# A change to a kernel

A Trainium2 kernel in raw Bass. Each change is traced through the code before it is run; then its result is given, and at the end why.

## The inputs

From the reference program:

~~~python
kernel_name = 'mk_gnn_resnorm_d4_gnn_r32_eda0b3'
~~~

The reference program's inputs, by name, type and shape:

~~~text
x: float32 [3125, 64]
src: int32 [100000]
dst: int32 [100000]
edge_attr_16: float32 [100000, 16]
edge_attr_64: float32 [100000, 64]
edge_attr_9: float32 [100000, 9]
edge_type_64: int32 [100000]
edge_weight1: float32 [100000, 1]
L0_gnn_W_l: float32 [64, 64]
L0_gnn_b_l: float32 [64]
L0_gnn_W_r: float32 [64, 64]
L0_gnn_b_r: float32 [64]
L0_gnn_W_e: float32 [16, 64]
L0_gnn_att: float32 [4, 16]
L0_gnn_bias: float32 [64]
L0_gnn_gamma: float32 [64]
L0_gnn_beta: float32 [64]
L1_gnn_Wq: float32 [64, 128]
L1_gnn_Cqk: float32 [64, 9, 128]
L1_gnn_Cv: float32 [64, 9, 128]
L1_gnn_k_w1: float32 [64, 64]
L1_gnn_k_b1: float32 [64]
L1_gnn_k_w2: float32 [64, 128]
L1_gnn_k_b2: float32 [128]
L1_gnn_v_w1: float32 [64, 64]
L1_gnn_v_b1: float32 [64]
L1_gnn_v_w2: float32 [64, 128]
L1_gnn_v_b2: float32 [128]
L1_gnn_W_out: float32 [128, 64]
L1_gnn_W_self: float32 [64, 64]
L1_gnn_gamma: float32 [64]
L1_gnn_beta: float32 [64]
L2_gnn_Wq: float32 [64, 64]
L2_gnn_bq: float32 [64]
L2_gnn_Wk: float32 [64, 64]
L2_gnn_bk: float32 [64]
L2_gnn_Wv: float32 [64, 64]
L2_gnn_bv: float32 [64]
L2_gnn_Wo: float32 [64, 64]
L2_gnn_bo: float32 [64]
L2_gnn_Wf: float32 [64, 64]
L2_gnn_bf: float32 [64]
L2_gnn_gamma: float32 [64]
L2_gnn_beta: float32 [64]
L3_gnn_basis: float32 [64, 64, 64]
L3_gnn_comp: float32 [64, 64]
L3_gnn_bias: float32 [64]
L3_gnn_res_w: float32 [64, 64]
L3_gnn_res_b: float32 [64]
L3_gnn_gamma: float32 [64]
L3_gnn_beta: float32 [64]
~~~

## The kernel

This version passes the check below. Parts that the changes do not touch are left out, as marked.

~~~python
import concourse.bass as bass
from concourse import mybir
from contextlib import ExitStack
F32 = mybir.dt.float32
I32 = mybir.dt.int32
BF16 = mybir.dt.bfloat16
F32R = mybir.dt.float32r
ALU = mybir.AluOpType
ACT = mybir.ActivationFunctionType
AX = mybir.AxisListType
NODES, EDGES, D = 3125, 100000, 64
P = 128
K = 25
NP = NODES // K
NPAD = P * K
C = 8
J = 784
NCH = J // C
# ... lines 19 to 21 left out
CH = 16
HEADS = [4, 8, 4, 4]
SUMS = [68, 136, 68, 64]
ROW = [s + h for s, h in zip(SUMS, HEADS)]
# ... lines 26 to 39 left out
def graph_kernel(nc, x, dst_shifted, src, ea16t, ea64t, ea9t, etype, ew, w64, we8, cfix, w1, w2, b1, b2, wout, vecs, basis,
# ... lines 41 to 47 left out
    kv_tab, q2_tab = dram("kv_tab", [NPAD, 128]), dram("q2_tab", [NPAD, 64])
# ... lines 49 to 60 left out
    with top:
        def sb(name, shape, dt=F32, ctx=top):
            return ctx.enter_context(nc.sbuf_tensor(unique(name), shape, dt))
# ... lines 64 to 67 left out
        WO_T = sb("WO_T", [P, 64])
        RESW_T = sb("RESW_T", [64, 64])
        COMP_T = sb("COMP_T", [64, 64])
        IDENT = sb("IDENT", [P, P])
# ... lines 72 to 80 left out
        SC = [sb(f"SC{b}", [P, max(ROW), 1 + C]) for b in range(2)]
# ... lines 82 to 87 left out
        def phase_semaphore(name):
            sem = nc.alloc_semaphore(unique(name))
# ... lines 90 to 97 left out
        class Steps:
            def __init__(self, eng, sem, base=0):
                self.eng, self.sem, self.base, self.n = eng, sem, base, 0
            def do(self, ins):
                ins.then_inc(self.sem, 1)
                self.n += 1
                return ins
            def wait(self, back=0):
                self.eng.wait_ge(self.sem, self.base + (self.n - back))
            def then(self, ins):
                self.do(ins)
                self.wait()
        def chunks(eng, step, peeled=2):
# ... lines 111 to 117 left out
        def all_chunks(step):
            for t in range(NCH):
                step(t, t // 2, t % 2, t == 0, t == NCH - 1)
        def wait(eng, sem, value):
            if not isinstance(value, int) or value > 0:
                eng.wait_ge(sem, value)
                if eng is nc.sync and not isinstance(value, int):
                    eng.sem_inc(parked, 1)
# ... lines 126 to 141 left out
        with ExitStack() as ctx:
# ... lines 143 to 165 left out
            with nc.Block() as block:
                @block.sync
                def _(sp):
# ... lines 169 to 178 left out
                    sp.dma_start(VEC[:, :], vecs.to_broadcast([P, V_ALL])).then_inc(loaded, 16)
# ... lines 180 to 198 left out
                def _(pool):
                    nc.gpsimd.memset(ONES[:, :], 1.0).then_inc(consts, 1)
                    nc.gpsimd.memset(IDENT[:, :], 0.0).then_inc(consts, 1)
                    nc.gpsimd.iota(TH[:, :], [[1, KT]], base=0, channel_multiplier=K).then_inc(consts, 1)
                    pool.wait_ge(consts, 3)
                    nc.gpsimd.affine_select(out=IDENT[:, :], in_=IDENT[:, :], compare_op=ALU.not_equal, fill=1.0,
                                            base=0, pattern=[[-1, P]], channel_multiplier=1).then_inc(consts, 1)
# ... lines 206 to 277 left out
                def _(pe):
                    pe.wait_ge(diagonal, 1)
                    nc.tensor.matmul(FB[:, 0:SEGS], ONES[:, :], FD[:, :, :].rearrange("p q c -> p (q c)"),
                                     start=True, stop=True).then_inc(firsts_out, 1)
                    pe.wait_ge(loaded, 64)
                    nc.tensor.transpose(PR[0][0:64, 0:64], wcol("res_w"), IDENT[0:64, 0:64]).then_inc(tposed, 1)
                    nc.tensor.transpose(PR[1][0:64, 0:64], wcol("comp"), IDENT[0:64, 0:64]).then_inc(tposed, 1)
        def project(weights, n_out, biases, tables, keep, spread_at=None, spread_tab=spread, width=64, relations=None):
            per = 512 // n_out
            units = [(k, min(per, K - k)) for k in range(0, K, per)]
            with ExitStack() as ctx:
# ... lines 289 to 306 left out
                with nc.Block() as block:
# ... lines 308 to 336 left out
                    def _(act):
                        for g, (k0, m) in enumerate(GROUPS):
                            act.wait_ge(t_done, g + 1)
                            nc.scalar.activation(XT[:, k0 * P:(k0 + m) * P], PT[g % 2][0:64, 0:m * P], ACT.Copy)\
                              .then_inc(t_copied, 1)
                        if relations is not None:
                            for g in range(8):
                                act.wait_ge(rel_w, g + 1)
                                nc.scalar.activation(whi_all[:, :, 8 * g:8 * g + 8],
                                                     PW[g % 2][:, :].rearrange("i (o r) -> i r o", o=8), ACT.Copy)\
                                  .then_inc(rel_hi, 1)
                    @block.vector
                    def _(v):
                        if doubles:
                            nc.vector.tensor_copy(XD[:, :, :], X[:, :, :].rearrange("p k f -> p (k f)").unsqueeze(2)
                                                  .to_broadcast([P, K * D, 2])).then_inc(doubled, 1)
                        for u, (k0, m) in enumerate(units):
                            v.wait_ge(m_done, u + 1)
                            nc.vector.tensor_tensor(
                                TAB[:, k0:k0 + m, :],
                                PO[u % 4][:, 0:m * n_out].rearrange("p (k n) -> p k n", k=m),
                                biases.unsqueeze(1).to_broadcast([P, m, n_out]), ALU.add).then_inc(m_copied, 1)
# ... lines 359 to 370 left out
                    def _(pool):
                        if spread_at is not None:
                            pool.wait_ge(spread_zeroed, 16 * BLANKS)
                            for k in range(K):
                                pool.wait_ge(m_copied, k // per + 1)
                                pool.indirect_dma_start(
                                    out=spread_tab, in_=TAB[:, k, spread_at:spread_at + width], in_offset=None,
                                    out_offset=bass.IndirectOffsetOnAxis(ap=START_AT[:, k:k + 1], axis=0),
                                    bounds_check=EPAD - 1, oob_is_err=False).then_inc(scattered, 16)
                            pool.wait_ge(scattered, 16 * K)
# ... lines 381 to 400 left out
        def project_relations(WHI, WLO):
            with ExitStack() as ctx:
# ... lines 403 to 418 left out
                with nc.Block() as block:
                    @block.gpsimd
                    def _(pool):
                        for k0, m in GROUPS[1:]:
                            nc.gpsimd.tensor_copy(XX[:, k0:k0 + m, 0, :], X[:, k0:k0 + m, :]).then_inc(doubled, 1)
                            nc.gpsimd.tensor_copy(XX[:, k0:k0 + m, 1, :], X[:, k0:k0 + m, :]).then_inc(doubled, 1)
# ... lines 425 to 486 left out
                    def _(v):
# ... lines 488 to 506 left out
                        for r in range(4):
                            m = min(8 * r + 8, K) - 8 * r
                            v.wait_ge(res_done, r + 1)
                            nc.vector.tensor_tensor(
                                KEEP[:, 8 * r:8 * r + m, :], PT[r % 2][:, 0:m * 64].rearrange("p (k n) -> p k n", k=m),
                                vec("res_b").unsqueeze(1).to_broadcast([P, m, 64]), ALU.add).then_inc(res_copied, 1)
# ... lines 513 to 516 left out
                    def _(sp):
                        for k in range(K):
                            sp.wait_ge(act_copied, 4 * k + 4)
                            sp.wait_ge(dve_copied, 4 * k + 4)
                            sp.dma_start(rel_v[k, :, :], YS[k % 2][:, :]).then_inc(stored[k % 2], 16)
                        sp.wait_ge(stored[0], 16 * ((K + 1) // 2))
                        sp.wait_ge(stored[1], 16 * (K // 2))
        def row_view(tab, t):
            return tab.rearrange("(p j) f -> p j f", j=J)[:, bass.ds(t * C, C), :]
        def before(n, b):
            return n - (1 - b)
        class Edges:
            def __init__(self, ctx, layer, tables, indices):
                self.layer, self.tables, self.indices = layer, tables, indices
                self.H, self.R = HEADS[layer], SUMS[layer]
                self.FE = self.H * CH
                self.weights = self.R > self.FE
# ... lines 534 to 539 stand in the diff
                self.G = [self.pair(f"G{g}", [P, C, w]) for g, (_, w, _) in enumerate(tables)]
                if layer == 0:
                    turns = ctx.enter_context(nc.psum_tensor(unique("TURNS"), [P, 1024], F32))
                    rows_of = lambda n: turns[:, 0:n * (1 + C)].rearrange("p (r j) -> p r j", j=1 + C)
                    self.MSG, self.XI = rows_of(R), [rows_of(64)] * 2
                else:
                    self.MSG = (self.wide("MSG", R) if layer > 1 else sb("MSG", [P, R, 1 + C], F32, ctx))
                if layer == 1:
                    decays = ctx.enter_context(nc.psum_tensor(unique("DECAYS"), [P, 1024], F32))
                    self.DEC = [decays[:, 0:112 * (1 + C)].rearrange("p (r j) -> p r j", j=1 + C),
                                sb("DEC_REST", [P, R - 112, 1 + C], F32, ctx)]
                else:
                    self.DEC = self.pair("DEC", [P, R, 1 + C])
                self.OUT = self.pair("OUT", [P, C, R + H])
                if layer != 2:
                    self.EX = self.pair("EX", [P, 2, H, C])
                self.ARG = sb("ARG", [P, 2, H, C], F32, ctx)
                self.LG = sb("LG", [P, H, 1 + C], F32, ctx)
                self.BR = sb("BR", [P, H, 1 + C], F32, ctx)
                if layer != 1:
                    self.T1 = sb("T1", [P, C, self.FE], F32, ctx)
                self.idx_in, self.attr_in, self.stored = (
                    [self.sem(f"{name}{b}") for b in range(2)] for name in ("idx_in", "attr_in", "stored"))
                self.rows_in = [[self.sem(f"rows{g}_in{b}") for b in range(2)] for g in range(len(tables))]
                self.ready, self.a_steps, self.b_steps = self.sem("ready"), self.sem("a_steps"), self.sem("b_steps")
# ... lines 565 to 577 stand in the diff
                                   .rearrange("p (a h j) -> p a h j", a=2, h=H) for b in range(2)]
                    self.HOLD = self.pair("HOLD", [P, 64, 1 + C]) if layer == 0 else self.DEC
                    self.FIRST = sb("FIRST", [P, 64], F32, ctx)
# ... lines 581 to 587 stand in the diff
                return [sb(f"{name}{b}", shape, dt, self.ctx) for b in range(2)]
            def wide(self, name, rows):
                two_banks = self.ctx.enter_context(nc.psum_tensor(unique(name), [P, 1024], F32))
                return two_banks[:, 0:rows * (1 + C)].rearrange("p (r j) -> p r j", j=1 + C)
            def bank(self, name):
                return self.ctx.enter_context(nc.psum_tensor(unique(name), [P, 512], F32))
            def constants(self, eng):
                fills = [(SC[1][:, 0:self.R, :], 0.0), (self.MS[1], NEG), (self.BR[:, :, :], NEG)]
                if self.running_max:
                    fills += [(self.LG[:, :, 0:1], NEG)]
# ... lines 598 to 600 left out
                fills += [(self.OUT[b][:, :, self.R:], 0.0) for b in range(2)]
# ... lines 602 to 604 left out
            def first_rows(self, pool, table):
                pool.indirect_dma_start(out=self.FIRST[:, :], out_offset=None, in_=table,
                                        in_offset=bass.IndirectOffsetOnAxis(ap=FIRST_DST[:, 0:1], axis=0))\
                    .then_inc(self.first_in, 16)
            def load_spread(self, sp, t, n, b, first):
                if not first:
                    wait(sp, self.raw_turned, t - 1)
                sp.dma_start(self.RAW[b][:, :, :], row_view(spread, t)).then_inc(self.raw_in[b], 16)
# ... lines 613 to 628 stand in the diff
                    self.same_factors(act, t, b, first)
                else:
                    nc.scalar.activation(self.HOLD[b][:, :, 1:1 + C],
                                         SAME[:, bass.ds(t * C, C)].unsqueeze(1).to_broadcast([P, 64, C]),
# ... lines 633 to 644 stand in the diff
                    wait(v, self.held, t + 1)
                flat = lambda ap: ap.rearrange("p f j -> p (f j)")
                nc.vector.tensor_tensor_scan(flat(self.XE[b][:, :, :]), flat(self.HOLD[b][:, 0:64, :]),
                                             flat(self.XI[b][:, :, :]), 0.0, ALU.mult, ALU.add)\
                    .then_inc(self.expanded, 1)
                wait(v, self.expanded, t + 1)
            def gathers(self, pool):
                def step(t, n, b, first, last):
                    wait(pool, self.idx_in[b], (n + 1) * (16 * len(self.indices)))
                    if not first:
                        if self.layer == 0:
                            wait(pool, self.weighted, t - 1)
# ... lines 657 to 663 stand in the diff
                                in_offset=bass.IndirectOffsetOnAxis(ap=self.IDX[which][b][:, c:c + 1], axis=0),
                            ).then_inc(self.rows_in[g][b], 16)
                chunks(pool, step)
# ... lines 667 to 673 stand in the diff
            def maxima(self, v, st, t, n, b, first):
                nc_v, H, MS = nc.vector, self.H, self.MS
                st.wait()
# ... lines 677 to 680 left out
                st.then(nc_v.tensor_tensor_scan(flat(MS[b][:, 0:H, :]), flat(self.BR[:, :, :]),
                                                flat(self.LG[:, :, :]), 0.0, ALU.add, ALU.max))
                if not first:
                    wait(v, self.exps_ready, t)
                st.do(nc_v.tensor_tensor(self.ARG[:, 0, :, :], MS[b][:, 0:H, 0:C], MS[b][:, 0:H, 1:1 + C],
                                         ALU.subtract))
                st.then(nc_v.tensor_tensor(self.ARG[:, 1, :, :], self.LG[:, :, 1:1 + C], MS[b][:, 0:H, 1:1 + C],
                                           ALU.subtract))
                nc_v.tensor_tensor(self.ARG[:, 0, :, :], self.ARG[:, 0, :, :], self.BR[:, :, 1:1 + C], ALU.add)\
# ... lines 690 to 699 stand in the diff
                        self.MSG[:, 0:FE, 1:1 + C].rearrange("p (h c) j -> p h c j", c=CH),
                        rows.rearrange("p j (h c) -> p h c j", c=CH), w, ALU.mult)
                    if self.layer == 0:
# ... lines 703 to 713 stand in the diff
                flat = lambda ap: ap.rearrange("p r j -> p (r j)")
                nc.vector.tensor_tensor_scan(flat(SC[b][:, 0:R, :]), flat(self.DEC[b][:, :, :]),
                                             flat(self.MSG[:, :, :]), 0.0, ALU.mult, ALU.add)\
                    .then_inc(self.scanned, 1)
                wait(v, self.scanned, t + 1)
            def carry_maxima(self, act, t, b):
                nc.scalar.activation(self.LG[:, :, 0:1], self.MS[b][:, :, C:C + 1], ACT.Copy)\
                  .then_inc(self.max_carried, 1)
            def n_decays(self):
# ... lines 723 to 728 stand in the diff
                    wait(act, self.scanned, t - 1)
                if self.running_max:
                    nc.scalar.activation(self.EX[b][:, :, :, :], self.ARG[:, :, :, :], ACT.Exp)\
                      .then_inc(self.exps_ready, 1)
                    if self.layer == 1:
                        return
                    wait(act, self.exps_ready, t + 1)
                    decay = self.EX[b][:, 0, :, :]
                    nc.scalar.activation(self.DEC[b][:, 0:FE, 1:1 + C].rearrange("p (h c) j -> p h c j", c=CH),
                                         decay.unsqueeze(2).to_broadcast([P, H, CH, C]), ACT.Copy)\
                      .then_inc(self.decays_ready, 1)
                    nc.scalar.activation(self.DEC[b][:, FE:R, 1:1 + C], decay, ACT.Copy)\
# ... lines 741 to 748 stand in the diff
                if not first:
                    wait(act, self.scanned, t - 1)
                act.sem_inc(parked, 1)
                nc.scalar.activation(self.DEC[b][:, :, 1:1 + C],
                                     SAME[:, bass.ds(t * C, C)].unsqueeze(1).to_broadcast([P, self.R, C]),
                                     ACT.Copy)\
                  .then_inc(self.decays_ready, 1)
            def store_rows(self, act, t, n, b, early):
                R, H = self.R, self.H
                wait(act, self.scanned, t + 1)
                if not early:
                    wait(act, self.stored[b], n * 16)
                WD = R + H if self.running_max else R
                nc.scalar.activation(self.OUT[b][:, :, 0:WD], SC[b][:, 0:WD, 1:1 + C].rearrange("p r j -> p j r"),
                                     ACT.Copy).then_inc(self.copied_out, 1)
# ... lines 764 to 766 left out
            def drain_stores(self, act):
                for b in range(2):
                    wait(act, self.stored[b], NCH // 2 * 16)
        def edges_0(src_ap):
            with ExitStack() as ctx:
# ... lines 772 to 792 left out
                with nc.Block() as block:
                    @block.sync
                    def _(sp):
# ... lines 796 to 808 left out
                        def step(t, n, b, first, last):
# ... lines 810 to 835 left out
                        for b in range(2):
                            wait(sp, wkv_stored[b], NCH // 2 * 16)
                        wait(sp, spread_q_zeroed, NCH * 16)
                    @block.gpsimd
                    def _(pool):
                        e.first_rows(pool, xr_tab)
                        e.gathers(pool)
                    @block.tensor
                    def _(pe):
# ... lines 845 to 873 left out
                        def step(t, n, b, first, last):
                            if first:
                                wait(pe, we_in, 16)
                                project_attributes(0, 0, 0, True)
                                wait(pe, w_in, 16 * 4)
                                hide(0, 0, 0, True)
                                wait(pe, b2_in, 16 * 4)
                            weigh(t, b, 0, first)
                            if not last:
                                project_attributes(t + 1, n + b, 1 - b, False)
                                hide(t + 1, n + b, 1 - b, False)
                            weigh(t, b, 1, False)
                        chunks(pe, step)
                    @block.scalar
                    def _(act):
                        wait(act, e.ready, e.N_READY)
                        def breaks(t):
                            nc.scalar.activation(e.BR[:, :, 1:1 + C], BREAK[:, t * C:t * C + C].unsqueeze(1)
                                                 .to_broadcast([P, 4, C]), ACT.Copy).then_inc(broken, 1)
# ... lines 893 to 899 left out
                        def take_weights(t, n, b, half):
# ... lines 901 to 903 left out
                            nc.scalar.activation(WKV[b][:, 4 * half:4 * half + 4, :].rearrange("p c n -> p (c n)"),
                                                 WK[:, :], ACT.Copy).then_inc(wkv_out, 1)
                        def step(t, n, b, first, last):
# ... lines 907 to 927 left out
                    def _(v):
# ... lines 929 to 944 left out
                        def logits(t, n, b, first):
                            LG = e.LG
                            st = Steps(v, e.a_steps, t * 6)
                            wait(v, own_added, t + 1)
                            wait(v, e.rows_in[0][b], (n + 1) * (16 * C))
# ... lines 950 to 954 left out
                            if not first:
                                wait(v, e.args_ready, t)
                            nc.vector.tensor_reduce(LG[:, :, 1:1 + C].rearrange("p h j -> p j h"),
# ... lines 958 to 963 left out
                        def step(t, n, b, first, last):
                            if first:
                                e.expand(v, 0, 0, 0, True)
                                add_own(0, 0)
                            logits(t, n, b, first)
                            if not last:
                                e.expand(v, t + 1, n + b, 1 - b, False)
                            e.sums(v, t, n, b, first, e.G[0][b][:, :, :])
                            if not last:
                                add_own(t + 1, 1 - b)
                        chunks(v, step)
# ... lines 975 to 1022 stand in the diff
                            e.sums(v, t, n, b, first, e.G[0][b][:, :, 64:128])
                        chunks(v, step)
        def edges_3():
            with ExitStack() as ctx:
                e = Edges(ctx, 3, [(rel_tab, 64, "rel")], {"rel": relidx})
                EW_IN = sb("EW_IN", [P, J], F32, ctx)
                EW = ctx.enter_context(nc.psum_tensor(unique("EW"), [P, 1024], F32))
                ew_in, ew_turned = e.sem("ew_in"), e.sem("ew_turned")
                with nc.Block() as block:
                    @block.sync
                    def _(sp):
                        def step(t, n, b, first, last):
                            e.load_indices(sp, t, n, b, first)
                            if first:
                                sp.dma_start(EW_IN[:, :], ew).then_inc(ew_in, 16)
                        all_chunks(step)
                    @block.gpsimd
                    def _(pool):
                        e.gathers(pool)
                    @block.scalar
                    def _(act):
                        wait(act, e.ready, e.N_READY)
                        def step(t, n, b, first, last):
                            e.factors(act, t, n, b, first)
                            e.store_rows(act, t, n, b, first)
                        all_chunks(step)
                        e.drain_stores(act)
                    @block.vector
                    def _(v):
                        e.constants(nc.vector)
                        wait(v, e.ready, e.N_READY)
                        wait(v, ew_in, 16)
                        for a in (0, 512):
                            nc.vector.tensor_copy(EW[:, a:min(a + 512, J)], EW_IN[:, a:min(a + 512, J)])\
                              .then_inc(ew_turned, 1)
                        wait(v, ew_turned, 2)
                        def step(t, n, b, first, last):
                            wait(v, e.rows_in[0][b], (n + 1) * (16 * C))
                            e.sums(v, t, n, b, first, e.G[0][b][:, :, :], EW[:, bass.ds(t * C, C)])
                        chunks(v, step)
        def edges_1(src_ap):
            with ExitStack() as ctx:
# ... lines 1065 to 1068 left out
                SRC = sb("SRC", [P, J], I32, ctx)
# ... lines 1070 to 1078 left out
                high, low, split, sent = e.sem("high"), e.sem("low"), e.sem("split"), e.sem("sent")
# ... lines 1080 to 1087 left out
                src_in, flagged, broken = e.sem("src_in"), e.sem("flagged"), e.sem("broken")
# ... lines 1089 to 1091 left out
                with nc.Block() as block:
                    @block.sync
                    def _(sp):
                        sp.dma_start(SRC[:, :], src_ap).then_inc(src_in, 16)
# ... lines 1096 to 1098 left out
                        def step(t, n, b, first, last):
                            if not first:
                                wait(sp, made, t * 2 - 2)
                            if t == 1:
                                wait(sp, e.rows_in[0][0], 16 * C)
# ... lines 1104 to 1113 left out
                            sp.dma_start(SH_LAST[:, :], ea9t[bass.ds(t, 1), 0, 4 * C * P:5 * C * P]
                                         .to_broadcast([P, C * P])).then_inc(last_in, 16)
# ... lines 1116 to 1120 left out
                    def _(pool):
# ... lines 1122 to 1124 left out
                        wait(pool, src_in, 16)
# ... lines 1126 to 1129 left out
                        def messages(t, n, b):
                            wait(pool, e.exps_ready, t + 1)
                            wait(pool, col_used, t * 2 + 2)
                            wait(pool, e.scanned, t)
                            wait(pool, rest_scanned, t)
                            if t < NCH - 2:
                                wait(pool, e.args_ready, t + 2)
# ... lines 1137 to 1141 left out
                        def step(t, n, b, first, last):
                            wait(pool, turned, t - 1)
                            for col in range(C):
                                if col == 4:
                                    if t >= 4:
                                        messages(t - 4, n - 2, b)
                                    if t >= 1:
                                        low_part(t - 1, 1 - b)
                                at = t * C + col
                                pool.indirect_dma_start(
                                    out=e.G[0][b][:, col, :], out_offset=None, in_=x1_tab,
                                    in_offset=bass.IndirectOffsetOnAxis(ap=SRC[:, at:at + 1], axis=0),
                                ).then_inc(e.rows_in[0][b], 16)
# ... lines 1155 to 1159 left out
                    def _(pe):
                        wait(pe, w_in, 32)
                        wait(pe, cf_lo, 1)
                        def turn(t, n, b, first):
                            wait(pe, e.rows_in[0][b], (n + 1) * (16 * C))
# ... lines 1165 to 1187 left out
                        def step(t, n, b, first, last):
                            if first:
                                turn(0, 0, 0, True)
                            column(t, b, 0, first)
                            if not last:
                                turn(t + 1, n + b, 1 - b, False)
                            for c in range(1, C):
                                column(t, b, c, first)
                        chunks(pe, step)
                    @block.scalar
                    def _(act):
# ... lines 1199 to 1202 left out
                        def split_last(t, b):
                            wait(act, made, t * 2 + 1)
                            wait(act, col_done, t * 2 - 2)
                            nc.scalar.activation(X4[b][:, :], LAST[:, :], ACT.Copy, scale=ODD[:, 0:1]).then_inc(high, 1)
                            wait(act, low, t + 1)
                            nc.scalar.activation(X4[b][:, :], LAST[:, :], ACT.Copy).then_inc(split, 1)
                        def send_weights(t, b):
                            nc.scalar.activation(e.MSG[:, :, 0:1], SC[1 - b][:, 0:136, C:C + 1], ACT.Copy)\
                              .then_inc(sent, 1)
                            nc.scalar.activation(e.MSG[:, 128:136, 1:1 + C], e.EX[b][:, 1, :, :], ACT.Copy)\
                              .then_inc(sent, 1)
                        def decays(t, b):
                            wait(act, e.exps_ready, t + 1)
                            wait(act, e.scanned, t)
# ... lines 1217 to 1228 left out
                        nc.scalar.activation(CF_HI[:, :], CF_LAST, ACT.Copy).then_inc(cf_hi, 1)
# ... lines 1230 to 1232 left out
                        def step(t, n, b, first, last):
# ... lines 1234 to 1236 left out
                            nc.scalar.activation(e.BR[:, :, 1:1 + C], BREAK[:, t * C:t * C + C].unsqueeze(1)
                                                 .to_broadcast([P, 8, C]), ACT.Copy).then_inc(broken, 1)
# ... lines 1239 to 1250 left out
                        wait(act, rest_scanned, NCH - 1)
# ... lines 1252 to 1254 left out
                        wait(act, rest_scanned, NCH)
# ... lines 1256 to 1258 left out
                    def _(v):
# ... lines 1260 to 1309 left out
                        def logits(t, n, b, first, beside):
# ... lines 1311 to 1313 left out
                            if not first:
                                wait(v, e.args_ready, t)
# ... lines 1316 to 1328 left out
                            if not first:
                                wait(v, e.exps_ready, t)
# ... lines 1331 to 1337 left out
                            nc.vector.tensor_tensor(e.ARG[:, 0, :, :], e.ARG[:, 0, :, :], e.BR[:, :, 1:1 + C], ALU.add)\
                              .then_inc(e.args_ready, 1)
                        def sums(t, n, b, first, beside):
                            wait(v, e.decays_ready, t * 3 + 3)
                            wait(v, e.scanned, t)
                            wait(v, sent, t * 2 + 2)
# ... lines 1344 to 1351 left out
                            nc.vector.tensor_tensor_scan(flat(SC[b][:, 0:112, :]), flat(e.DEC[0]),
                                                         flat(e.MSG[:, 0:112, :]), 0.0, ALU.mult, ALU.add)\
                              .then_inc(e.scanned, 1)
                        def step(t, n, b, first, last):
# ... lines 1356 to 1389 left out
        def finish_layer(layer):
            H, R, WD = HEADS[layer], SUMS[layer], ROW[layer]
            FE = H * CH
# ... lines 1393 to 1396 left out
            with ExitStack() as ctx:
                def s(name):
                    return phase_semaphore(name)
                def bank(name):
                    return ctx.enter_context(nc.psum_tensor(unique(name), [P, 512], F32))
# ... lines 1402 to 1423 left out
                MERGES = GROUPS if project_agg else GROUPS[0:5] + [(20, 5)]
                LAST = len(MERGES) - 1
                rows_in = [s(f"rows_in{g}") for g in range(len(MERGES))]
# ... lines 1427 to 1442 left out
                with nc.Block() as block:
                    @block.gpsimd
                    def _(pool):
                        carry_at = 6 if layer == 1 else 4
                        for k in range(K):
                            if k == carry_at:
                                pool.wait_ge(carry_nulled[layer], 16 * NULL_PARTS[layer])
                                pool.wait_ge(c_row, groups)
                                pool.indirect_dma_start(
                                    out=tab, in_=CROW[:, :], in_offset=None,
                                    out_offset=bass.IndirectOffsetOnAxis(ap=CARRY_AT[:, 0:1], axis=0),
                                    bounds_check=NPAD - 1, oob_is_err=False).then_inc(carried, 16)
                            pool.indirect_dma_start(
                                out=GN[:, k, :], out_offset=None, in_=scan_tabs[layer],
                                in_offset=bass.IndirectOffsetOnAxis(ap=END_AT[:, k:k + 1], axis=0),
                            ).then_inc(rows_in[min(k // 4, LAST)], 16)
                    @block.sync
                    def _(sp):
                        sp.wait_ge(carried, 16)
                        sp.dma_start(GC[:, :, :], tab.rearrange("(p k) f -> p k f", k=K)).then_inc(carry_in, 16)
                        if layer == 0:
                            null_carries(sp, 1, 0)
                        if layer == 1:
                            null_carries(sp, 2, 0)
                            null_carries(sp, 3, 0)
                        if layer == 3:
                            sp.wait_ge(done, 1)
                            sp.dma_start(out.rearrange("(p k) f -> p k f", k=K), X[N, :, :]).then_inc(stored, 16)
                            sp.wait_ge(stored, 16)
                    @block.tensor
                    def _(pe):
# ... lines 1474 to 1491 left out
                        for g, (k0, m) in enumerate(MERGES):
                            if project_agg:
                                weights = WO_T[:, :] if layer == 1 else wcol("Wo")
# ... lines 1495 to 1520 left out
                    def _(act):
                        for g in range(groups):
                            act.wait_ge(c_arg, g + 1)
                            nc.scalar.activation(CW[g][0:GR, 1:3, :], CW[g][0:GR, 1:3, :], ACT.Exp).then_inc(c_exp, 1)
# ... lines 1525 to 1570 left out
                    def _(v):
# ... lines 1572 to 1625 left out
                        def arguments(g):
# ... lines 1627 to 1630 left out
                            tt(GC[N, ks, R:WD], GC[N, ks, R:WD], MX[N, ks, :], ALU.subtract).then_inc(merge_arg, 1)
# ... lines 1632 to 1706 left out
                        for g, (k0, m) in enumerate(MERGES):
                            if layer < 2:
                                for ahead in ([0, 1] if g == 0 else [g + 1] if g < AHEAD else [g] if g > AHEAD else []):
                                    v.wait_ge(rows_in[ahead], 16 * MERGES[ahead][1])
                                    arguments(ahead)
                            else:
                                v.wait_ge(rows_in[g], 16 * m)
# ... lines 1714 to 1839 left out
~~~

## The check

Each version is built for the chip and then run in the instruction-level simulator with its race detector on. The run must end, and the outputs must be finite and agree with the reference within bounds. A version can fail by a data race, a semaphore race, a deadlock, NaN or inf, wrong values, a read of memory that it has not written, or a refusal by the build. The simulator fills memory that was never written with NaN and refuses most reads of bytes that still belong to an earlier tile. The race detector takes semaphore waits and drains, with what follows from them, as order. Queue order serves between TensorE's matmuls and transposes, except in the row-tile case below; on another engine it does not order a compute instruction's write after an earlier compute instruction's read, whatever the distance. It also counts as data races, when nothing orders them, two engines on one PSUM bank and 32-partition quadrant, reads included; two matmuls from different row tiles of one tiling mode into one bank and quadrant; and two Pool instructions in which different Q7 cores both read or both write the same 16 partitions, the cores being counted from each operand's start partition. A wait on an engine's compute instruction covers its earlier compute instructions. Most reads of SBUF or PSUM bytes last written under another tensor's name are refused, padding included.

## Change 1, to the kernel above

~~~diff
--- before.py
+++ after.py
@@ -534,6 +534,7 @@
                 self.running_max = layer < 2
                 self.ctx = ctx
                 self.N_READY = (10, 8, 7, 7)[layer]
+                self.gathered = C - 1 if layer == 2 else C
                 H, R = self.H, self.R
                 self.MS = [SC[b][:, R:R + H, :] for b in range(2)]
                 self.IDX = {n: self.pair(f"IDX_{n}", [P, C], I32) for n in indices}
@@ -565,13 +566,15 @@
                 self.args_ready, self.exps_ready = self.sem("args_ready"), self.sem("exps_ready")
                 self.decays_ready, self.scanned = self.sem("decays_ready"), self.sem("scanned")
                 self.max_carried = self.sem("max_carried")
+                if layer == 2:
+                    self.sent = self.sem("sent")
                 self.copied_out, self.weighted = self.sem("copied_out"), self.sem("weighted")
                 if layer in (0, 2):
                     self.RAW = self.pair("RAW", [P, C, 64])
                     if layer == 0:
                         self.XE = self.pair("XE", [P, 64, 1 + C])
                     else:
-                        self.XI = [self.wide(f"XI{b}", 64) for b in range(2)]
+                        self.XI = [self.wide("XI", 64)] * 2
                         rows_and_factors = ctx.enter_context(nc.psum_tensor(unique("XE"), [P, 1024], F32))
                         self.XE = [rows_and_factors[:, 0:64 * (1 + C)].rearrange("p (f j) -> p f j", j=1 + C)] * 2
                         self.EX = [rows_and_factors[:, 640 + 64 * b:704 + 64 * b]
@@ -581,7 +584,7 @@
                     self.raw_in = [self.sem(f"raw_in{b}") for b in range(2)]
                     self.raw_turned, self.held, self.expanded = (self.sem("raw_turned"), self.sem("held"),
                                                                  self.sem("expanded"))
-                    self.x_steps, self.first_in = self.sem("x_steps"), self.sem("first_in")
+                    self.first_in = self.sem("first_in")
             def sem(self, name):
                 return phase_semaphore(name)
             def pair(self, name, shape, dt=F32):
@@ -613,16 +616,13 @@
             def turn(self, act, t, n, b, first):
                 wait(act, self.raw_in[b], (n + 1) * 16)
                 if not first:
+                    wait(act, self.expanded, t)
                     if self.layer == 0:
-                        wait(act, self.expanded, t)
                         wait(act, self.scanned, t - 1)
-                    else:
-                        wait(act, self.expanded, t - 1)
-                if self.layer == 0:
-                    if first:
-                        wait(act, self.first_in, 16)
-                    carry = self.FIRST[:, :].unsqueeze(2) if first else self.XE[1 - b][:, :, C:C + 1]
-                    nc.scalar.activation(self.XI[b][:, :, 0:1], carry, ACT.Copy)
+                if first:
+                    wait(act, self.first_in, 16)
+                carry = self.FIRST[:, :].unsqueeze(2) if first else self.XE[1 - b][:, :, C:C + 1]
+                nc.scalar.activation(self.XI[b][:, :, 0:1], carry, ACT.Copy)
                 nc.scalar.activation(self.XI[b][:, :, 1:1 + C], self.RAW[b][:, :, :].rearrange("p j f -> p f j"),
                                      ACT.Copy).then_inc(self.raw_turned, 1)
                 if self.layer == 2:
@@ -633,12 +633,6 @@
                                          ACT.Copy).then_inc(self.held, 1)
             def expand(self, v, t, n, b, first):
                 wait(v, self.raw_turned, t + 1)
-                if self.layer == 2:
-                    st = Steps(v, self.x_steps, t)
-                    if first:
-                        wait(v, self.first_in, 16)
-                    before_ = self.FIRST[:, :].unsqueeze(2) if first else self.XE[1 - b][:, :, C:C + 1]
-                    st.then(nc.vector.tensor_copy(self.XI[b][:, :, 0:1], before_))
                 if self.layer == 2:
                     wait(v, self.decays_ready, t + 1)
                 else:
@@ -657,7 +651,7 @@
                         else:
                             wait(pool, self.scanned, t - 1)
                     pool.sem_inc(parked, 1)
-                    for c in range(C):
+                    for c in range(self.gathered):
                         for g, (tab, _, which) in enumerate(self.tables):
                             pool.indirect_dma_start(
                                 out=self.G[g][b][:, c, :], out_offset=None, in_=tab,
@@ -667,7 +661,7 @@
             def load_indices(self, sp, t, n, b, first):
                 if not first:
                     for g in range(len(self.tables)):
-                        wait(sp, self.rows_in[g][b], n * (16 * C))
+                        wait(sp, self.rows_in[g][b], n * (16 * self.gathered))
                 for name, source in self.indices.items():
                     sp.dma_start(self.IDX[name][b][:, :], source[:, bass.ds(t * C, C)])\
                       .then_inc(self.idx_in[b], 16)
@@ -690,10 +684,10 @@
                     .then_inc(self.args_ready, 1)
             def sums(self, v, t, n, b, first, rows, weight=None):
                 H, FE, R = self.H, self.FE, self.R
-                st = Steps(v, self.b_steps, t * (2 + (self.weights and self.layer > 0)))
+                st = Steps(v, self.b_steps, t * (1 if self.layer == 2 else 2))
                 wait(v, self.decays_ready, (t + 1) * self.n_decays())
                 if self.layer == 2:
-                    wait(v, self.exps_ready, t + 1)
+                    wait(v, self.sent, t * 2 + 2)
                 if weight is None:
                     w = self.EX[b][:, 1, :, :].unsqueeze(2).to_broadcast([P, H, CH, C])
                     ins = nc.vector.tensor_tensor(
@@ -703,11 +697,13 @@
                         ins.then_inc(self.weighted, 1)
                     else:
                         st.do(ins)
-                    st.do(nc.vector.tensor_copy(self.MSG[:, FE:R, 1:1 + C], self.EX[b][:, 1, :, :]))
+                    if self.layer == 0:
+                        st.do(nc.vector.tensor_copy(self.MSG[:, FE:R, 1:1 + C], self.EX[b][:, 1, :, :]))
                 else:
                     st.do(nc.vector.tensor_tensor(self.MSG[:, :, 1:1 + C], rows.rearrange("p j f -> p f j"),
                                                   weight.unsqueeze(1).to_broadcast([P, FE, C]), ALU.mult))
-                st.do(nc.vector.tensor_copy(self.MSG[:, :, 0:1], SC[1 - b][:, 0:R, C:C + 1]))
+                if self.layer != 2:
+                    st.do(nc.vector.tensor_copy(self.MSG[:, :, 0:1], SC[1 - b][:, 0:R, C:C + 1]))
                 st.wait()
                 if not first:
                     wait(v, self.copied_out, t - 1)
@@ -723,6 +719,10 @@
                 return 2 if self.running_max else 1
             def factors(self, act, t, n, b, first):
                 H, FE, R = self.H, self.FE, self.R
+                if self.layer == 2:
+                    wait(act, self.scanned, t)
+                    nc.scalar.activation(self.MSG[:, :, 0:1], SC[1 - b][:, 0:R, C:C + 1], ACT.Copy)\
+                      .then_inc(self.sent, 1)
                 if self.layer != 3:
                     wait(act, self.args_ready, t + 1)
                 if not first:
@@ -741,8 +741,11 @@
                       .then_inc(self.decays_ready, 1)
                     return
                 if self.layer == 2:
-                    nc.scalar.activation(self.EX[b][:, 1, :, :], self.ARG[:, 1, :, :], ACT.Exp)\
+                    nc.scalar.activation(self.EX[b][:, 1, :, :], self.ARG[:, 1, :, :], ACT.Exp, scale=1.0 / D ** 0.5)\
                       .then_inc(self.exps_ready, 1)
+                    wait(act, self.exps_ready, t + 1)
+                    nc.scalar.activation(self.MSG[:, FE:R, 1:1 + C], self.EX[b][:, 1, :, :], ACT.Copy)\
+                      .then_inc(self.sent, 1)
                 else:
                     self.same_factors(act, t, b, first)
             def same_factors(self, act, t, b, first):
@@ -975,48 +978,107 @@
         def edges_2(src_ap):
             with ExitStack() as ctx:
                 e = Edges(ctx, 2, [(kv_tab, 128, "src")], {"src": src_ap})
+                N = slice(0, NP)
+                SRC = sb("SRC", [P, J], I32, ctx)
+                SRC_F = sb("SRC_F", [P, NCH], F32, ctx)
+                NODE, NODE_F = sb("NODE", [P, K], I32, ctx), sb("NODE_F", [P, K], F32, ctx)
+                KV = sb("KV", [P, K, 128], F32, ctx)
+                HOT = sb("HOT", [P, K, P], F32, ctx)
+                SPREAD, PICK = e.bank("SPREAD"), e.bank("PICK")
+                src_in, kv_in, numbered, cast = e.sem("src_in"), e.sem("kv_in"), e.sem("numbered"), e.sem("cast")
+                src_spread, hot, picked, placed = e.sem("src_spread"), e.sem("hot"), e.sem("picked"), e.sem("placed")
                 with nc.Block() as block:
                     @block.sync
                     def _(sp):
+                        sp.dma_start(SRC[:, :], src_ap).then_inc(src_in, 16)
                         def step(t, n, b, first, last):
                             e.load_indices(sp, t, n, b, first)
                             e.load_spread(sp, t, n, b, first)
+                            if first:
+                                sp.dma_start(KV[N, :, :], kv_tab[0:NODES, :].rearrange("(p k) f -> p k f", k=K))\
+                                  .then_inc(kv_in, 16)
                         all_chunks(step)
                     @block.gpsimd
                     def _(pool):
+                        nc.gpsimd.iota(NODE[:, :], [[1, K]], base=0, channel_multiplier=K).then_inc(numbered, 1)
                         e.first_rows(pool, q2_tab)
                         e.gathers(pool)
+                    @block.tensor
+                    def _(pe):
+                        wait(pe, cast, 2)
+                        wait(pe, kv_in, 16)
+                        def spread_sources(t):
+                            wait(pe, hot, t)
+                            nc.tensor.matmul(SPREAD[:, 0:P], SRC_F[:, t:t + 1].to_broadcast([P, P]), IDENT[:, :],
+                                             start=True, stop=True).then_inc(src_spread, 1)
+                        spread_sources(0)
+                        def step(t, n, b, first, last):
+                            wait(pe, hot, t + 1)
+                            if not last:
+                                spread_sources(t + 1)
+                            wait(pe, placed, t)
+                            for k in range(K):
+                                ins = nc.tensor.matmul(PICK[:, 0:128], HOT[N, k, :], KV[N, k, :], start=(k == 0),
+                                                       stop=(k == K - 1))
+                            ins.then_inc(picked, 1)
+                        all_chunks(step)
                     @block.scalar
                     def _(act):
                         wait(act, e.ready, e.N_READY)
+                        def place(t, b):
+                            wait(act, picked, t + 1)
+                            wait(act, e.scanned, t - 1)
+                            nc.scalar.activation(e.G[0][b][:, C - 1, :], PICK[:, 0:128], ACT.Copy).then_inc(placed, 1)
                         def step(t, n, b, first, last):
                             if first:
                                 e.turn(act, t, n, b, True)
+                                place(0, 0)
                             e.factors(act, t, n, b, first)
                             if not last:
                                 e.turn(act, t + 1, n + b, 1 - b, False)
+                                place(t + 1, 1 - b)
                             e.store_rows(act, t, n, b, first)
                         all_chunks(step)
                         e.drain_stores(act)
                     @block.vector
                     def _(v):
                         e.constants(nc.vector)
+                        wait(v, numbered, 1)
+                        nc.vector.tensor_copy(NODE_F[:, :], NODE[:, :]).then_inc(cast, 1)
+                        wait(v, src_in, 16)
+                        nc.vector.tensor_copy(SRC_F[:, :], SRC[:, :].rearrange("p (t c) -> p t c", c=C)[:, :, C - 1])\
+                          .then_inc(cast, 1)
+                        wait(v, cast, 2)
                         wait(v, e.ready, e.N_READY)
+                        def compare(t):
+                            wait(v, src_spread, t + 1)
+                            wait(v, picked, t)
+                            nc.vector.tensor_tensor(HOT[N, :, :], SPREAD[N, 0:P].unsqueeze(1).to_broadcast([NP, K, P]),
+                                                    NODE_F[N, :].unsqueeze(2).to_broadcast([NP, K, P]), ALU.is_equal)\
+                              .then_inc(hot, 1)
+                        compare(0)
                         def scores(t, n, b, first):
-                            st = Steps(v, e.a_steps, t * 3)
-                            wait(v, e.rows_in[0][b], (n + 1) * (16 * C))
+                            st = Steps(v, e.a_steps, t * 2)
+                            wait(v, e.rows_in[0][b], (n + 1) * (16 * e.gathered))
+                            wait(v, placed, t + 1)
                             st.then(nc.vector.tensor_tensor(e.T1[:, :, :], e.G[0][b][:, :, 0:64],
                                                             e.XE[b][:, :, 1:1 + C].rearrange("p f j -> p j f"),
                                                             ALU.mult))
                             st.then(nc.vector.tensor_reduce(e.LG[:, :, 0:C].rearrange("p h j -> p j h"),
                                                             e.T1[:, :, :].rearrange("p j (h c) -> p j h c", c=CH),
                                                             AX.X, ALU.add))
-                            st.then(nc.vector.tensor_scalar(e.LG[:, :, 0:C], e.LG[:, :, 0:C], 1.0 / D ** 0.5, -5.0,
-                                                            ALU.mult, ALU.max))
                             if not first:
                                 wait(v, e.exps_ready, t)
-                            nc.vector.tensor_scalar(e.ARG[:, 1, :, :], e.LG[:, :, 0:C], 5.0, None, ALU.min)\
-                              .then_inc(e.args_ready, 1)
+                            nc.vector.tensor_scalar(e.ARG[:, 1, :, :], e.LG[:, :, 0:C], -5.0 * D ** 0.5, 5.0 * D ** 0.5,
+                                                    ALU.max, ALU.min).then_inc(e.args_ready, 1)
+                        def step(t, n, b, first, last):
+                            e.expand(v, t, n, b, first)
+                            if first:
+                                compare(1)
+                            scores(t, n, b, first)
+                            e.sums(v, t, n, b, first, e.G[0][b][:, :, 64:128])
+                            if not isinstance(t, int) or t + 2 < NCH:
+                                compare(t + 2)
                         def step(t, n, b, first, last):
                             e.expand(v, t, n, b, first)
                             scores(t, n, b, first)
~~~

### Trace

1. The hunks, in order.
 - `gathered` is 7 for layer 2, else 8.
 - A `sent` semaphore is added for layer 2. `XI` shrinks to one two-bank PSUM tensor used for both b. `x_steps` is dropped.
 - `turn`: for layer 2, ScalarE now copies the carry from `FIRST` or `XE` into column 0 of `XI`. `expand` loses that copy.
 - `gathers` and `load_indices` use `gathered`.
 - `sums`: for layer 2, the `MSG` weight rows and `MSG` column 0 move to ScalarE in `factors`. The wait becomes `sent`.
 - `factors`: exp gets a scale, and two `sent` increments are added.
 - `edges_2`: new SBUF tensors `SRC`, `SRC_F`, `NODE`, `NODE_F`, `KV`, `HOT`; banks `SPREAD` and `PICK`; a TensorE stream; `place`, `compare`, a shortened `scores`, and an added `step`.

2. PSUM room. Before: `XI` 4 banks, `XE`/`EX` 2, `MSG` 2, total 8. After: `XI` 2, `XE`/`EX` 2, `MSG` 2, `SPREAD` 1, `PICK` 1, total 8. The new SBUF is about 3136 + 392 + 200 + 12800 + 12800, roughly 29 KB per partition. The total cannot be formed from the printed lines.

3. Step counts. Does `t * (1 if self.layer == 2 else 2)` match? Layer 0: the multiply goes to `weighted`, and two copies go to `st`, so 2. Layer 3: multiply and copy, 2. Layer 2: only the multiply, 1. In `scores`, `a_steps` gets two `st.then`, base `t * 2`. All agree.

4. Gather counts. Layer 2 gathers 7 columns, and `rows_in` is awaited at `(n + 1) * (16 * e.gathered)` in `scores` and at `n * (16 * self.gathered)` in `load_indices`. Both use 112 per trip. Column 7 comes from `place`, which `scores` awaits by `wait(v, placed, t + 1)`. `place(t + 1, 1 - b)` waits for `scanned` at t, so the earlier reader of that `G` buffer, trip t-1, has ended.

5. Arithmetic. The clamp is now ±5·8 = ±40 on raw scores, and `scale=1.0 / D ** 0.5` brings it to ±5. It equals the old form.

6. Operands. VectorE may take one tensor input from PSUM. `compare` takes `SPREAD` (PSUM) and `NODE_F` (SBUF). The expand scan takes `HOLD` (SBUF) and `XI` (PSUM). The score multiply takes `G` (SBUF) and `XE` (PSUM). The weight multiply takes `G` (SBUF) and `EX` (PSUM). All are legal. `KV` and `HOT` are written and read on partitions 0 to 124 only, and `NODE_F` and `SRC_F` are written before `cast` reaches 2.

7. `XI` as one buffer. ScalarE writes trip t+1 after `wait(act, self.expanded, t)` with the argument t+1, so expand of trip t has finished reading it. `FIRST` is awaited by `first_in` on ScalarE before its read. `expand` then waits for `raw_turned`, which covers the earlier carry copy on that engine. This closes for the bytes of `XI`.

8. Does the moved carry read meet VectorE in a bank? `XE` is `rows_and_factors[:, 0:64 * (1 + C)]`, floats 0 to 575. The carry `self.XE[1 - b][:, :, C:C + 1]` reads floats 9f + 8. For f = 56 that is 512 and for f = 63 it is 575, both in the second 512-float bank. `EX[b]` lies at `640 + 64 * b`, so floats 640 to 767, the same second bank. All 128 partitions are in play on both sides.

9. Trip 0 by hand. VectorE: expand(0) makes `expanded` 1; scores(0) makes `args_ready` 1; `sums` waits for `decays_ready` 1 and `sent` 2, then multiplies with `w = self.EX[b][:, 1, :, :]`, a read of the second bank.
 ScalarE: `factors(0)` makes `sent` 1, passes `args_ready` 1, writes `EX`, copies to `MSG`, makes `sent` 2. Next comes `turn(1)`: `raw_in[1]` at 16, `expanded` at 1 (already reached), then the carry read of `XE`.

10. Does any wait order these two? VectorE starts on `sent` 2, and ScalarE goes on from that same instruction. ScalarE's waits in `turn(1)` are on a load that follows no VectorE event of this trip, and on `expanded` 1, which precedes the multiply. `scanned` at 1, which would cover the multiply, is first awaited in `store_rows(0)`, after `turn` and `place`. In the other direction, VectorE waits only for `sent`, not `raw_turned` 2, before the multiply. The two reads are unordered.
 The Trainium skill's PSUM page says two different engines on one bank and quadrant at once raise `PSUM_COLLISION`, a ScalarE read beside a VectorE read included. The check counts reads too.

11. Was it so before? The removed lines in `expand` did the carry with `nc.vector.tensor_copy`, on the engine that reads `EX`. ScalarE in `turn` then touched only `XI` and SBUF. So the conflict is new. A middle trip t repeats it: `sent` at 2t+2 frees VectorE, while `turn(t + 1)` needs only `expanded` t+1.

12. The TensorE stream. Where is `compare` called? `compare(0)` runs before the loop. The added `step` holds `compare(1)` and `compare(t + 2)`, but a second `def step` follows at the same indentation: `e.expand(v, t, n, b, first)`, `scores(t, n, b, first)`, then `e.sums`, and `chunks(v, step)`. Python binds the later one, so only `compare(0)` is ever issued and `hot` stops at 1.

13. Consequence. TensorE trip 0: `hot` 1 passes, `spread_sources(1)` waits for `hot` 1, the picks raise `picked` to 1. Trip 1: `wait(pe, hot, t + 1)` wants 2 and never gets it. ScalarE `place(1)` waits for `picked` 2, and VectorE scores(1) waits for `placed` 2. This is a certain hang in trip 1.

14. Other races. `HOT` would be guarded by `picked` and `SPREAD` by `hot`; `PICK` is guarded by `placed`. `MSG` column 0 is written after `scanned` t, so the previous scan has read it. These hold.

15. Weighing. Two faults stand. The bank conflict on the `XE`/`EX` bank comes in trip 0 of layer 2: ScalarE's carry read in `turn(1)` beside VectorE's weight multiply, both released by the same point, with no wait between. The hang comes only in trip 1, when `hot` stays at 1. Trip 0 must be executed before the stall. The forecast is a data race, met first, with the hang as the second candidate should the race be reported only after the run.

Verdict before the run: it fails with a data race (chance of passing: 2 in 100).

### Result

The version failed with a data race.

~~~text
PsumBankConflict: PSUM bank conflict (core 0): DVE READ(XE) and the earlier Activation READ(XE) both use PSUM bank 5, partitions 0-31, and nothing orders them: the earlier instruction is Activation instruction #2638 and engine DVE is only synchronized with Activation instructions through #2637.
Prior Instruction I-17665 : ACT Activation wait:S[expanded_2]>=1 out=[dt.float32@XI_set:[[1024, 128], [9, 64]]] in=[dt.float32@XE_set+8:[[1024, 128], [9, 64]], 0, 1, 0] func=ActivationFunctionType.Copy 
Current Instruction I-19829 : DVE TensorTensor wait:S[sent_2]>=2 out=[dt.float32@MSG_2_set+1:[[1024, 128], [9, 64], [1, 8]]] in=[dt.float32@G00_3_set+64:[[1024, 128], [1, 64], [128, 8]], dt.float32@XE_set+672:[[1024, 128], [8, 4], [0, 16], [1, 8]]] op=AluOpType.mult  update:S[b_steps_3]++1
~~~

## Trying a fix

Step 10 found this fault: bank 5 holds the last elements of the read at `XE_set+8`, the carry that Activation reads in `turn(1)`, and `XE_set+672`, the factor that DVE reads after `sent_2` reaches 2. `turn` needs a wait on `b_steps`. The second `def step` of steps 12 and 13 must go as well.

~~~diff
--- before.py
+++ after.py
@@ -620,4 +620,6 @@
                     if self.layer == 0:
                         wait(act, self.scanned, t - 1)
+                    else:
+                        wait(act, self.b_steps, t)
                 if first:
                     wait(act, self.first_in, 16)
@@ -1080,8 +1082,4 @@
                             if not isinstance(t, int) or t + 2 < NCH:
                                 compare(t + 2)
-                        def step(t, n, b, first, last):
-                            e.expand(v, t, n, b, first)
-                            scores(t, n, b, first)
-                            e.sums(v, t, n, b, first, e.G[0][b][:, :, 64:128])
                         chunks(v, step)
         def edges_3():
~~~

Layer 2 raises `b_steps` once a trip, at the weight multiply, so the carry read of `turn(t + 1)` now follows it; `expand` still waits for `raw_turned`. `factors(t)` precedes the new wait, so no cycle forms. The surviving `step` raises `hot` for every trip, and `compare(t + 2)` needs only picks of trip t+1. The left-out body of `chunks` is the main risk: its dynamic trips must stop before the last two. A pass is likely. Chance of passing: 85 in 100.

The patched version passed the check.

The run confirms that the patched version passes with both edits; no run tested either alone, and it was not run on a chip. The wait cures the conflict. It gives up the overlap of the multiply with the next `turn`, whose `RAW` copy reads no `XE` and did not need it. The forecast's `chunks` remark rests on left-out lines. The printed lines show no further place to mend.

## Why change 1 failed

The rule that decides comes from the check: two engines on one PSUM bank and 32-partition quadrant need an order, reads included, even where the bytes differ. Before the change the engine that reads `EX` also copied the carry, in `expand`, so that engine's own stream kept the two reads apart.

The second rule is Python's and the semaphore's: a later `def` of one name replaces the earlier, and a wait for a count needs that many increments.

A chip is exposed too. The Trainium skill's PSUM page measures a ScalarE read beside a VectorE read raising `PSUM_COLLISION`, mostly with wrong data, when they overlap (this kernel not run on one).

The trace in hindsight. The forecast before the first run was right. Steps 8 to 10 decided it, and they hold: the bank arithmetic, then the missing wait. The sums recount: 8 banks, and 3136 + 392 + 200 + 12800 + 12800 = 29328 bytes. Step 2 left the SBUF total open because lines are missing; that the failing version ran settles that it fits. The hang of steps 12 and 13 was not reached by that run; the code settles it. The patched version removes the later `def step` and ran to its end, which agrees with that reading, though no run showed the hang itself.

To carry over. When a copy moves to another engine, list the PSUM banks and quadrants that it reads or writes, strided last elements included, and find what orders it against each access of them by any other engine, its former one included, reads too.
